# A change to a kernel

A Trainium2 kernel in raw Bass. Each change is traced through the code before it is run; then its result is given, and at the end why.

## The inputs

From the reference program:

~~~python
kernel_name = 'mk_decoder_postln_d1_seqx_r8_77d78c'
~~~

The reference program's inputs, by name, type and shape:

~~~text
x: float32 [64, 128, 128]
ctx_1024: float32 [64, 77, 128]
L0_attn_W_in: float32 [128, 512]
L0_attn_conv_w: float32 [256, 4]
L0_attn_conv_b: float32 [256]
L0_attn_W_x: float32 [256, 96]
L0_attn_W_dt: float32 [64, 256]
L0_attn_b_dt: float32 [256]
L0_attn_A_log: float32 [256, 16]
L0_attn_D: float32 [256]
L0_attn_W_out: float32 [256, 128]
L0_xattn_Wq: float32 [128, 128]
L0_xattn_Wk: float32 [128, 128]
L0_xattn_Wv: float32 [128, 128]
L0_xattn_gru_wih: float32 [384, 128]
L0_xattn_gru_whh: float32 [384, 128]
L0_xattn_gru_bih: float32 [384]
L0_xattn_gru_bhh: float32 [384]
L0_xattn_slot_norm_w: float32 [128]
L0_xattn_input_norm_w: float32 [128]
L0_ffn_Wr: float32 [128, 8]
L0_ffn_br: float32 [8]
L0_ffn_W1: float32 [8, 128, 512]
L0_ffn_W2: float32 [8, 512, 128]
~~~

## The kernel

This version passes the check below. Parts that the changes do not touch are left out, as marked.

~~~python
from contextlib import ExitStack
import concourse.bass as bass
from concourse import mybir
ALU = mybir.AluOpType
ACT = mybir.ActivationFunctionType
F32 = mybir.dt.float32
BF16 = mybir.dt.bfloat16
I32 = mybir.dt.int32
AX_X = mybir.AxisListType.X
P = 128
GB = 4
T = GB * P
# ... lines 13 to 19 left out
def after(count_per_group, k, g):
    return g * count_per_group + (k + 1)
def need(eng, sem, value):
    if isinstance(value, int) and value <= 0:
        return
    eng.wait_ge(sem, value)
# ... lines 26 to 28 left out
def places(nc, stage):
    def sb(name, shape, dt=F32):
        return stage.enter_context(nc.sbuf_tensor(name, shape, dt))
    def psum(name, shape, dt=F32):
        return stage.enter_context(nc.psum_tensor(name, shape, dt))
    def sem(name):
        return stage.enter_context(nc.semaphore(name))
    return sb, psum, sem
def build_program(nc, t, out):
# ... lines 38 to 40 left out
    NS = t["L0_attn_A_log"].shape[1]
    R = t["L0_attn_W_dt"].shape[0]
    C = DI // P
    NG = B // GB
    NT = B * L
    assert L == P and D == P and C == 2 and R + 2 * NS == 96 and T == 512 and NG % 2 == 0
    NE = t["L0_ffn_Wr"].shape[1]
    xs = nc.dram_tensor("sorted_x", [NE * NT + SPARE, XROW], F32).ap()
    with ExitStack() as stack:
        ident = stack.enter_context(nc.sbuf_tensor("ident", [P, P], F32))
# ... lines 51 to 60 left out
        with ExitStack() as first_two:
            M = ctx_in.shape[1]
# ... lines 63 to 69 left out
            with ExitStack() as stage:
                mamba_stage(nc, t, *places(nc, stage), x1T, ident, made, NG, NS, C, R)
            with ExitStack() as stage:
                slot_stage(nc, t, *places(nc, stage), x1T, ident, made, xs, pieces, base, base_start, e_index, NG)
        with ExitStack() as stage:
            expert_stage(nc, t, *places(nc, stage), ident, xs, pieces, base, base_start, e_index, out)
def mamba_stage(nc, t, sb, psum, sem, x1T, ident, made, NG, NS, C, R):
# ... lines 77 to 84 stand in the diff
    SLOTS = 4
    M = t["ctx_1024"].shape[1]
    SCALE = float(P) ** -0.5
    whhT, kq_rows, vw_rows, kq_stored, vw_stored = made
    w_in = sb("w_in", [P, 4 * P])
    w_conv = sb("w_conv", [P, KW, C * P])
# ... lines 91 to 94 left out
    a_neg = sb("a_neg", [P, C, NS])
# ... lines 96 to 101 left out
    eps_col = sb("eps_col", [P, 1])
    x_tok = sb("x_tok", [P, GB, P])
    xdbl = sb("xdbl", [XW, T])
    xb = sb("xb", [P, 2, C, T])
    sz = sb("sz", [P, GB, C * P])
    relu = sb("relu", [P, C, T])
# ... lines 108 to 114 stand in the diff
    state = sb("state", [P, RING, C, T])
    hc = sb("hc", [P, RING, C, T])
    conv_row = hc[:, 1].rearrange("p c t -> p (c t)").rearrange("p (f k) -> p f k", k=KW)
    early = hc[:, 2:4].rearrange("p r c t -> p (r c t)")
    wq, wk, wv = (early[:, k * P:(k + 1) * P] for k in range(3))
    wih, whh, wihT = (early[:, 3 * (k + 1) * P:3 * (k + 2) * P] for k in range(3))
# ... lines 121 to 130 left out
    cent = sb("cent", [P, T])
    sq = sb("sq", [P, T])
    lnv = sq
    bc_dram = nc.dram_tensor("bc_rows", [2, 2, NS, T], F32).ap()
    ps_misc = [psum(f"ps_misc{i}", [P, T]) for i in range(2)]
# ... lines 136 to 144 left out
    b_loaded = [sem(f"b_loaded{s}") for s in range(len(POOL_FEEDS))]
    c_loaded = [sem(f"c_loaded{s}") for s in range(SLOTS)]
    misc_full = sem("misc_full")
    tail_full = sem("tail_full")
    act_pre = sem("act_pre")
    act_tail = sem("act_tail")
    z_full = sem("z_full")
    z_gated = sem("z_gated")
    yt_full = sem("yt_full")
# ... lines 154 to 159 stand in the diff
    state_ready = sem("state_ready")
    hc_ready = sem("hc_ready")
    y_added = sem("y_added")
    yz_ready = sem("yz_ready")
    x1_ready = sem("x1_ready")
    sp_passed = sem("sp_passed")
    pool_done = sem("pool_done")
    s_loaded = sem("s_loaded")
    s_made = sem("s_made")
    s_copied = sem("s_copied")
    ctx_loaded = sem("rows_loaded")
    u_full = sem("unit_full")
# ... lines 172 to 189 stand in the diff
    def apre(name, g):
        return after(len(ACT_PRE), ACT_PRE.index(name), g)
    def atail(name, g):
        return after(len(ACT_TAIL), ACT_TAIL.index(name), g)
    def ppre(name, g):
        return after(len(POOL_PRE), POOL_PRE.index(name), g)
    def unit(name, g):
        return after(len(UNITS), UNITS.index(name), g)
    def fed_count(feeds, g, n):
        return g * len(feeds) + len([m for m in feeds if m <= n])
    def c_value(g, n):
        return (g * 2 + n // 2 // SLOTS + 1) * 16
    def op_bank(g, n, c):
# ... lines 203 to 208 stand in the diff
    def over_c(ap):
        return ap.rearrange("p (o t) -> p o t", o=1).broadcast_to([P, C, T])
    def x_slot(g):
        return x1T[:, bass.ds(g * T, T)]
    block = nc.Block()
    blk = block.__enter__()
    @blk.sync
    def _(sp):
        sp.dma_start(x_tok[:], xv[:, 0]).then_inc(x_loaded, 16)
        for dst, src in [
            (w_in[:], t["L0_attn_W_in"]),
            (conv_row.rearrange("p c k -> p (c k)"), t["L0_attn_conv_w"].rearrange("(o c) k -> o (c k)", o=1).broadcast_to([P, C * P * KW])),
# ... lines 221 to 224 left out
            (a_neg[:], t["L0_attn_A_log"].rearrange("(c p) n -> p c n", p=P)),
# ... lines 226 to 237 left out
        def load_ctx(g):
            need(sp, u_full, unit("P", g - 1))
            sp.dma_start(ctx[:], t["ctx_1024"][g * GB:(g + 1) * GB].rearrange("b m d -> m b d")).then_inc(ctx_loaded, 16)
        def store_kq(g):
            sp.wait_ge(u_read, unit("K", g))
            sp.dma_start(kq_rows[g], kq_out[:]).then_inc(kq_stored, 16)
        def store_vw(g):
            sp.wait_ge(u_read, unit("V1", g))
            sp.dma_start(vw_rows[g, 0:2 * P].rearrange("(k p) f -> p k f", p=P), vw_out[:, 0:2]).then_inc(vw_stored, 16)
            sp.wait_ge(u_read, unit("V2", g))
            sp.dma_start(vw_rows[g, 2 * P:GB * M], vw_out[0:UNIT_ROWS[2], 2]).then_inc(vw_stored, 16)
        load_ctx(0)
        def store_rows(g, par):
            sp.wait_ge(act_pre, apre("dbl", g))
# ... lines 252 to 266 left out
        sp.wait_ge(misc_full, misc("xT", 0))
# ... lines 268 to 272 left out
        def group(g, par, first, last):
            if g + 2 < NG:
                sp.wait_ge(misc_full, misc("xT", g + 1))
# ... lines 276 to 295 left out
    def _(pool):
        pool.memset(ident[:], 0.0).then_inc(consts_pool, 1)
# ... lines 298 to 302 left out
        def prepare(g, par, name):
            if name == "dt":
                pool.wait_ge(act_pre, apre("ln", g))
                pool.tensor_tensor(dt[:, par], relu[:], softp[:], ALU.add).then_inc(pool_pre, 1)
            if name == "dtx":
                need(pool, pool_pre, ppre("dt", g))
                pool.wait_ge(act_pre, apre("xb1", g))
                pool.tensor_tensor(dtx[:, par], dt[:, par], xb[:, par], ALU.mult).then_inc(pool_pre, 1)
            if name == "first":
                pool.wait_ge(pool_pre, ppre("dtx", g))
                pool.sem_inc(pool_done, 1)
                pool.memset(dt[:, par].rearrange("p c (b l) -> p (c b) l", l=P)[:, :, 0:1], HUGE).then_inc(pool_pre, 1)
        def feed(g, par, n):
            s = POOL_FEEDS.index(n)
            pool.wait_ge(b_loaded[s], g * 16 + 16)
            if s == 0:
                pool.wait_ge(pool_pre, ppre("dtx", g))
            need(pool, state_ready, after(U, n * C + C - 1, g) - RING * C)
            pool.tensor_tensor(inp[:, n % RING], dtx[:, par], over_c(b_rows[:, s]), ALU.mult).then_inc(pool_fed, 1)
# ... lines 322 to 324 left out
        def group(g, par, first, last):
            for n in range(NS):
                slot = n // 2 % SLOTS
                pool.wait_ge(state_ready, after(U, n * C + C - 1, g))
                need(pool, y_added, after(NS, n, g) - RING)
                pool.wait_ge(c_loaded[slot], c_value(g, n))
                if first and n == 1:
                    pool.wait_ge(w_scaled, KW)
                if first and n == 2:
                    pool.wait_ge(s_made, 4)
                pool.tensor_tensor(hc[:, n % RING], state[:, n % RING], over_c(c_rows[:, slot, n % 2]), ALU.mult).then_inc(hc_ready, 1)
# ... lines 336 to 344 left out
    def _(act):
        act.wait_ge(w_loaded, 16 * NW)
        act.preload_act_table_set("natural_log_exp_and_others")
        act.activation(a_neg[:], a_neg[:], ACT.Exp).then_inc(a_ready, 1)
        act.wait_ge(a_ready, 1)
        act.mul(a_neg[:], a_neg[:], -1.0).then_inc(a_ready, 1)
        act.wait_ge(a_ready, 2)
        act.wait_ge(consts_pool, 4)
        act.wait_ge(w_scaled, KW)
        def prepare(g, par, name):
            c = int(name[-1]) if name[-1] in "01" else 0
            if name == "xT":
                act.wait_ge(misc_full, misc("xT", g))
                act.copy(x_slot(g), ps_misc[BANK["xT"]][:]).then_inc(act_pre, 1)
            if name in ("xb0", "xb1"):
                if c == 0:
                    need(act, y_added, after(NS, 0, g - 2))
                    need(act, pool_pre, ppre("dtx", g - 2))
                act.wait_ge(misc_full, misc(name, g))
                act.activation(xb[:, par, c], ps_misc[BANK[name]][:], ACT.Silu, bias=conv_b[:, c:c + 1]).then_inc(act_pre, 1)
            if name == "dbl":
                act.wait_ge(misc_full, misc("dbl", g))
                need(act, bc_stored, 16 * g)
                act.copy(xdbl[:], ps_misc[BANK["dbl"]][0:XW]).then_inc(act_pre, 1)
            if name == "BT":
                act.wait_ge(misc_full, misc("BT", g))
                need(act, dve_fed, fed_count(DVE_FEEDS, g - 1, -1))
                act.copy(b_tok[:, par], ps_misc[BANK["BT"]][:, 0:GB * XW].rearrange("p (b w) -> p b w", w=XW)[:, :, R:R + NS]).then_inc(act_pre, 1)
            if name in ("relu0", "relu1"):
                act.wait_ge(misc_full, misc(f"dt{c}", g))
                need(act, pool_pre, ppre("dt", g - 1))
                act.activation(relu[:, c], ps_misc[BANK[f"dt{c}"]][:], ACT.Relu, bias=b_dt[:, c:c + 1]).then_inc(act_pre, 1)
            if name in ("abs0", "abs1"):
                act.activation(softp[:, c], ps_misc[BANK[f"dt{c}"]][:], ACT.Abs, bias=b_dt[:, c:c + 1]).then_inc(act_pre, 1)
            if name == "exp":
                act.wait_ge(act_pre, apre("abs1", g))
                act.activation(softp[:], softp[:], ACT.Exp, scale=-1.0).then_inc(act_pre, 1)
# ... lines 382 to 387 stand in the diff
                act.wait_ge(z_full, after(2, k, g))
                act.activation(sz[:, 2 * k:2 * k + 2].rearrange("p b f -> p (b f)"), ps_misc[BANK[f"z{k}"]][:], ACT.Silu).then_inc(z_gated, 1)
        def turned(g, c):
            act.wait_ge(yt_full, after(C, c, g))
            if c == 0:
                need(act, tail_full, after(2, 0, g - 1))
            act.copy(yzT[:, c], ps_misc[BANK[f"y{c}"]][:]).then_inc(yt_read, 1)
        def centred(g):
            act.wait_ge(tail_full, after(2, 0, g))
            need(act, x1_ready, g)
            act.copy(cent[:], ps_misc[BANK["out"]][:]).then_inc(act_tail, 1)
            act.activation(sq[:], ps_misc[BANK["out"]][:], ACT.Square).then_inc(act_tail, 1)
        def log_variance(g):
            act.wait_ge(tail_full, after(2, 1, g))
# ... lines 402 to 408 stand in the diff
            if name == "P":
                act.copy(ctxT[:], bank[:, 0:GB * M]).then_inc(u_read, 1)
            elif name == "K":
                need(act, kq_stored, 16 * g)
                act.activation(kq_out[:], bank[:, 0:GB * M], ACT.Copy, scale=w_slot[:, 0:1]).then_inc(u_read, 1)
            else:
                k = int(name[1])
                need(act, vw_stored, 32 * g)
                act.copy(vw_out[0:UNIT_ROWS[k], k], bank[0:UNIT_ROWS[k], 0:3 * P]).then_inc(u_read, 1)
# ... lines 418 to 425 stand in the diff
        prepare(0, 0, "xb1")
        act.preload_act_table_set("natural_log_exp_and_others")
        for name in ("dbl", "BT", "relu0", "abs0", "relu1", "abs1", "exp", "ln"):
            prepare(0, 0, name)
        act.wait_ge(s_loaded, 16 * 7)
        act.mul(w_slot[:], w_slot[:], SCALE).then_inc(s_copied, 1)
        act.wait_ge(s_made, 1)
        act.copy(wihT, ps_y[:, 0:2].rearrange("p b c d -> p (b c d)")[:, 0:3 * P]).then_inc(s_copied, 1)
        act.wait_ge(s_made, 2)
        act.copy(whhT[:], ps_y[:, 2:4].rearrange("p b c d -> p (b c d)")[:, 0:3 * P]).then_inc(s_copied, 1)
        act.wait_ge(s_made, 3)
        act.activation(kq_w[:], ps_op[2][:, 0:P], ACT.Copy, scale=w_input[:, 0:1]).then_inc(s_copied, 1)
        act.wait_ge(s_made, 4)
        act.activation(vw_w[:], ps_op[1][:, 0:3 * P], ACT.Copy, scale=w_input[:, 0:1]).then_inc(s_copied, 1)
# ... lines 440 to 452 stand in the diff
                        prepare(g + 1, 1 - par, "xb0")
# ... lines 454 to 473 stand in the diff
        centred(NG - 1)
        log_variance(NG - 1)
        root(NG - 1)
    @blk.vector
    def _(dve):
        dve.wait_ge(w_loaded, 16 * NW)
        dve.wait_ge(consts_pool, 4)
        for k in range(KW):
            dve.tensor_tensor(w_conv[:, k], w_in[:, 0:C * P], conv_row[:, :, k], ALU.mult).then_inc(w_scaled, 1)
        dve.tensor_scalar_add(centre[:], ident[:], -1.0 / P).then_inc(w_scaled, 1)
        for c in range(C):
            dve.tensor_scalar(d_diag[:, c], ident[:], d_col[:, c:c + 1], None, ALU.mult).then_inc(w_scaled, 1)
        dve.wait_ge(w_scaled, KW + 3)
        dve.tensor_reduce(w_mean[:], w_out[:], AX_X, ALU.add).then_inc(w_scaled, 1)
        dve.wait_ge(w_scaled, KW + 4)
        dve.tensor_scalar_mul(w_mean[:], w_mean[:], 1.0 / P).then_inc(w_scaled, 1)
        dve.wait_ge(w_scaled, KW + 5)
        for c in range(C):
            dve.tensor_scalar(w_out[:, c], w_out[:, c], w_mean[:, c:c + 1], None, ALU.subtract).then_inc(w_scaled, 1)
        def gated(g):
            dve.wait_ge(y_added, after(NS, NS - 1, g))
            need(dve, tail_full, after(2, 0, g - 1))
            dve.wait_ge(z_gated, after(2, 1, g))
            dve.tensor_tensor(yz[:].rearrange("p b c d -> p (b c d)"), ps_y[:].rearrange("p b c d -> p (b c d)"),
# ... lines 498 to 504 stand in the diff
            dve.wait_ge(b_spread, fed_count(DVE_FEEDS, g, n))
            need(dve, state_ready, after(U, n * C + C - 1, g) - RING * C)
            dve.tensor_tensor(inp[:, n % RING], dtx[:, par], over_c(ps_b[:]), ALU.mult).then_inc(dve_fed, 1)
# ... lines 508 to 519 stand in the diff
                if n + 1 in DVE_FEEDS:
                    feed(g, par, n + 1)
                elif n == NS - 1 and not last:
                    feed(g + 1, 1 - par, 0)
                scan(g, par, n, 0)
                scan(g, par, n, 1)
                if not first and n == 3:
                    gated(g - 1)
                if not first and n == 12:
                    normed(g - 1)
        over_groups(group)
        gated(NG - 1)
        normed(NG - 1)
    @blk.tensor
# ... lines 534 to 545 stand in the diff
                c = int(name[2])
# ... lines 547 to 555 stand in the diff
                for c in range(C):
                    ins = pe.matmul(bank[0:XW], w_x[:, c], xb[:, par, c], start=c == 0, stop=c == C - 1)
            if name == "BT":
                pe.wait_ge(act_pre, apre("dbl", g))
                for b in range(GB):
                    ins = pe.transpose(bank[:, b * XW:(b + 1) * XW], xdbl[:, b * P:(b + 1) * P], ident[0:XW, 0:XW])
            if name in ("dt0", "dt1"):
                c = int(name[2])
# ... lines 564 to 573 stand in the diff
                pe.wait_ge(act_pre, apre(f"xb{k}", g + 1))
# ... lines 575 to 589 stand in the diff
            else:
                pe.wait_ge(yt_read, after(C, 0, g))
            for b in range(GB):
                ins = pe.transpose(ps_misc[BANK[f"y{c}"]][:, b * P:(b + 1) * P], yz[:, b, c], ident[:])
# ... lines 594 to 610 stand in the diff
            bank = ps_misc[BANK[name]]
            if name == "P":
                pe.wait_ge(ctx_loaded, 16 * g + 16)
                if last:
                    pe.wait_ge(z_gated, after(2, 1, g))
                else:
                    pe.wait_ge(act_pre, apre("abs1", g + 1))
                for b in range(GB):
# ... lines 619 to 625 stand in the diff
                pe.wait_ge(u_read, unit(UNITS[UNITS.index(name) - 1], g))
                ins = pe.matmul(bank[0:UNIT_ROWS[k], 0:3 * P], ctxT[:, k * P:k * P + UNIT_ROWS[k]], vw_w[:], start=True, stop=True)
            ins.then_inc(u_full, 1)
        def start_y(g, par):
            need(pe, yz_ready, g)
            for b in range(GB):
                for c in range(C):
                    pe.matmul(ps_y[:, b, c], xb[:, par, c, b * P:(b + 1) * P], d_diag[:, c], start=b % 2 == 0 and c == 0, stop=False, skip_group_check=True)
        def add_y(g, par, n):
            pe.wait_ge(hc_ready, after(NS, n, g))
            for b in range(GB):
                for c in range(C):
                    ins = pe.matmul(ps_y[:, b, c], hc[:, n % RING, c, b * P:(b + 1) * P], ident[:], start=False, stop=n == NS - 1,
                                    is_transpose=True, skip_group_check=True)
            ins.then_inc(y_added, 1)
        def spread_b(g, par, n):
            if n == 0:
                pe.wait_ge(act_pre, apre("BT", g))
            need(pe, dve_fed, fed_count(DVE_FEEDS, g, n) - 1)
# ... lines 645 to 654 stand in the diff
        for j, w in enumerate((wih, whh)):
            for k in range(3):
                ins = pe.transpose(ps_y[:, 2 * j:2 * j + 2].rearrange("p b c d -> p (b c) d")[:, k], w[:, k * P:(k + 1) * P], ident[:])
            ins.then_inc(s_made, 1)
        pe.matmul(ps_op[2][:, 0:P], wk, wq, start=True, stop=True).then_inc(s_made, 1)
# ... lines 660 to 704 stand in the diff
ITERS = 3
def slot_stage(nc, t, sb, psum, sem, x1T, ident, made, xs, pieces, base, base_start, e_index, NG):
    M = t["ctx_1024"].shape[1]
    NQ = NG // 2
    SCALE = float(P) ** -0.5
    RING = 8
# ... lines 711 to 720 left out
    place_of = {unit: n for n, unit in enumerate(units)}
# ... lines 722 to 744 left out
    sq = [sb(f"sq{k}", [P, T]) for k in range(2)]
# ... lines 746 to 755 left out
    at = [sb(f"at{k}", [M, T]) for k in range(2)]
# ... lines 757 to 778 left out
    which = [sb(f"which{k}", [P, GB]) for k in range(FOUR)]
# ... lines 780 to 827 left out
    u_read = sem("u_read")
# ... lines 829 to 950 left out
    def _(pool):
# ... lines 952 to 979 left out
        def root(n):
            pool.wait_ge(meaned, n + 1)
            pool.tensor_tensor(rs[n % 2][:], ms[n % 2][:], m_half[:], ALU.pow).then_inc(rooted, 1)
        def halve(n):
            wait_h(pool, n)
            need(pool, state_made, ev(STATE, "keep", n - 2))
            pool.tensor_scalar(half[n % 2][:], h_in(n), 0.5, None, ALU.mult).then_inc(halved, 1)
        def residual(g):
            hold(pool, state_made, ev(STATE, "h", place_of[g, ITERS - 1]), passed2[1])
            need(pool, u_full, g - 1)
            pool.tensor_tensor(res2[g % 2][:], h[g % RING][:], x1T[:, g * T:(g + 1) * T], ALU.add).then_inc(summed, 1)
        def over_e(ap):
            return ap.rearrange("p (b o) -> p b o", o=1).broadcast_to([P, GB, NE])
        def logits(g):
# ... lines 994 to 999 left out
            pool.tensor_tensor(lg[k][:], tok[k][:, :, P:], over_e(rstd2[k][:]), ALU.mult).then_inc(logits_made, 1)
            hold(pool, logits_made, ev(LOGITS, "scaled", g), passed2[1])
            pool.tensor_tensor(lg[k][:], lg[k][:], b_r[:].rearrange("p (o e) -> p o e", o=1).broadcast_to([P, GB, NE]), ALU.add).then_inc(logits_made, 1)
# ... lines 1003 to 1012 left out
        def labels(g):
            k = g % 2
            hold(pool, choice_made, ev(CHOICE, "top", g), passed2[1])
            pool.tensor_scalar(row[k][:, :, P], top[g % FOUR][:], 0.5, 0.5, ALU.mult, ALU.add).then_inc(labels_made, 1)
# ... lines 1017 to 1019 left out
        def last_labels(g):
            k, r = g % 2, kept_row(g)
            hold(pool, choice_made, ev(CHOICE, "top", g), passed2[1])
            pool.tensor_scalar(row[r][:, :, P], top[g % FOUR][:], 0.5, 0.5, ALU.mult, ALU.add).then_inc(last_rows[k], 1)
# ... lines 1024 to 1070 left out
    def _(act):
        def sum_ctx(g, batches):
# ... lines 1073 to 1075 left out
            for b in batches:
                act.activation(ctx_sq[:, k, b], ctx[:, k, b], ACT.Square, scale=SCALE, accum_out=ctx_ss[:, k, b:b + 1]).then_inc(ctx_sumsq[k], 1)
        def square(n):
            wait_h(act, n)
            need(act, ssq_full, n - 1)
            act.activation(sq[n % 2][:], h_in(n), ACT.Square).then_inc(squared, 1)
        def copy_scores(n):
            act.wait_ge(scores_full, n + 1)
            act.copy(sc[n % 2][:], ps_s[0:M]).then_inc(scored, 1)
        def exps(n):
# ... lines 1086 to 1088 left out
            for b in range(GB):
                act.activation(ex[p][0:M, b * P:(b + 1) * P], sc[p][:, b * P:(b + 1) * P], ACT.Exp,
                               bias=nmx[p][:, b:b + 1], scale=ctx_r[:, g % RING, b:b + 1], accum_out=se[p][:, b:b + 1]).then_inc(exped, 1)
        def gate_hn(n):
            act.wait_ge(hn_full, n + 1)
            need(act, reset_done, n)
            act.activation(hnb[:], ps_hn[:], ACT.Identity, bias=bias[:, 2:3], scale=0.5).then_inc(hn_read, 1)
        def gate_r(n):
            act.wait_ge(r_full, n + 1)
            act.activation(tr[:], ps_r[:], ACT.Tanh, bias=bias[:, 0:1], scale=0.5).then_inc(r_read, 1)
        def gate_z(n):
            act.wait_ge(z_full, n + 1)
            need(act, state_made, ev(STATE, "mix", n - 1))
            act.activation(tz[:], ps_z[:], ACT.Tanh, bias=bias[:, 1:2], scale=0.5).then_inc(z_read, 1)
# ... lines 1103 to 1105 left out
        def read_u(g, part):
            act.wait_ge(u_full, g + 1)
            need(act, rows_done, g - FOUR + 1)
            bank = ps_u if part == 0 else ps_rs
            act.copy(tok[g % FOUR][:, 2 * part:2 * part + 2].rearrange("p b d -> p (b d)"), bank[:, 0:2 * (P + NE)]).then_inc(u_read, 1)
        def route_tanh(g):
# ... lines 1112 to 1115 left out
            act.activation(route[g % FOUR][:], lg[g % FOUR][:], ACT.Tanh, scale=0.5).then_inc(routed, 1)
# ... lines 1117 to 1151 left out
    def _(dve):
# ... lines 1153 to 1155 left out
        def maxima(n):
# ... lines 1157 to 1160 left out
            dve.tensor_tensor(sc[p][:], sc[p][:], ps_rs[0:M], ALU.mult).then_inc(maxima_made, 1)
# ... lines 1162 to 1166 left out
            dve.scalar_tensor_tensor(nmx[p][:], mx[p][:], -1.0, ctx_r[:, g % RING], ALU.mult, ALU.mult).then_inc(maxima_made, 1)
        def normaliser(n):
# ... lines 1169 to 1173 left out
            dve.tensor_tensor(rser[p][:], rse[p][0:M], ctx_r[:, g % RING], ALU.mult).then_inc(inverse_made, 1)
# ... lines 1175 to 1185 left out
        def reset(n):
            dve.wait_ge(hn_read, n + 1)
            dve.wait_ge(r_read, n + 1)
            dve.scalar_tensor_tensor(rh[:], tr[:], 1.0, hnb[:], ALU.add, ALU.mult).then_inc(reset_done, 1)
        def new_in(n):
            dve.wait_ge(reset_done, n + 1)
            dve.wait_ge(xn_full, n + 1)
            dve.tensor_tensor(pre[:], rh[:], ps_xn[:], ALU.add).then_inc(pre_done, 1)
        def kept(n):
            dve.wait_ge(z_read, n + 1)
            dve.wait_ge(halved, n + 1)
            dve.scalar_tensor_tensor(keep[:], tz[:], 1.0, half[n % 2][:], ALU.add, ALU.mult).then_inc(state_made, 1)
        def mixed(n):
            dve.wait_ge(new_read, n + 1)
            dve.scalar_tensor_tensor(mix[:], tz[:], 1.0, nn[:], ALU.subtract, ALU.mult).then_inc(state_made, 1)
        def new_h(n):
# ... lines 1202 to 1205 left out
            dve.scalar_tensor_tensor(h[g % RING][:], mix[:], -0.5, keep[:], ALU.mult, ALU.add).then_inc(state_made, 1)
        def end_residual(g):
            dve.wait_ge(u_full, g - 1)
            dve.wait_ge(state_made, ev(STATE, "h", place_of[g, ITERS - 1]))
            dve.tensor_tensor(res2[g % 2][:], h[g % RING][:], x1T[:, g * T:(g + 1) * T], ALU.add).then_inc(end_summed, 1)
        def statistics(g):
            k = g % FOUR
            dve.wait_ge(u_read, 2 * g + 2)
# ... lines 1214 to 1228 left out
        def end_scaled(g):
            k = g % FOUR
            dve.wait_ge(end_rooted, g - END + 1)
            dve.tensor_tensor(lg[k][:], tok[k][:, :, P:], over_e(rstd2[k][:]), ALU.mult).then_inc(end_logits, 1)
            hold(dve, end_logits, ev(END_LOGITS, "scaled", g - END), passed2[0])
            dve.tensor_tensor(lg[k][:], lg[k][:], over_b(b_r[:]), ALU.add).then_inc(end_logits, 1)
# ... lines 1235 to 1244 left out
        def highest(g):
# ... lines 1246 to 1251 left out
            dve.scalar_tensor_tensor(cand[k][:], cand[k][:], float(NE), over_b(e_index[:]), ALU.mult, ALU.add).then_inc(choice_made, 1)
            hold(dve, choice_made, ev(CHOICE, "cand", g), passed2[0])
            dve.tensor_reduce(which[k][:], cand[k][:], AX_X, ALU.min).then_inc(choice_made, 1)
        def chosen_expert(g):
# ... lines 1256 to 1260 left out
            dve.tensor_tensor_scan(upto[k][:].rearrange(flat), carry[:].rearrange(flat), hot[k][:].rearrange(flat), 0.0, ALU.mult, ALU.add).then_inc(choice_made, 1)
        def ranks(g):
# ... lines 1263 to 1266 left out
            dve.tensor_tensor(place[k][:], ranked, base[:].rearrange("p (e o) -> p e o", o=1).broadcast_to([P, NE, GB]), ALU.add).then_inc(ranks_made, 1)
# ... lines 1268 to 1338 left out
    def _(pe):
        made_u = [0]
        made_counts = [0]
        def make_u(g, n):
# ... lines 1343 to 1350 left out
            for b in range(GB):
                at_col = (b % 2) * (P + NE)
                bank = ps_u if b < 2 else ps_rs
# ... lines 1354 to 1460 left out
def expert_stage(nc, t, sb, psum, sem, ident, xs, pieces, base, base_start, e_index, out):
# ... lines 1462 to 1563 left out
    def _(pool):
# ... lines 1565 to 1574 left out
        def root(j, buf, pair):
            pool.wait_ge(veps_done, pair + 1)
            w = width(j)
            pool.tensor_tensor(rstd3[:, buf:buf + w], veps3[:, buf:buf + w], m_half3[:, 0:w], ALU.pow).then_inc(rooted3, 1)
# ... lines 1579 to 1592 left out
    def _(act):
# ... lines 1594 to 1600 left out
        def tile(j, buf, turn, half):
# ... lines 1602 to 1608 left out
            if within(j, 5):
                last, last_turn = earlier(buf, turn, 5)
# ... lines 1611 to 1613 left out
    def _(dve):
# ... lines 1615 to 1670 left out
        def tile(j, buf, turn, half):
# ... lines 1672 to 1675 left out
            if within(j, 3):
                last, last_turn = earlier(buf, turn, 3)
# ... lines 1678 to 1738 left out
~~~

## The check

Each version is built for the chip and then run in the instruction-level simulator with its race detector on. The run must end, and the outputs must be finite and agree with the reference within bounds. A version can fail by a data race, a semaphore race, a deadlock, NaN or inf, wrong values, a read of memory that it has not written, or a refusal by the build. The simulator fills memory that was never written with NaN and refuses most reads of bytes that still belong to an earlier tile.

## Change 1, to the kernel above

~~~diff
--- before.py
+++ after.py
@@ -77,8 +77,13 @@
     KW = t["L0_attn_conv_w"].shape[1]
     XW = R + 2 * NS
     U = NS * C
-    POOL_FEEDS = [1, 6, 9, 13]
-    DVE_FEEDS = [n for n in range(NS) if n not in POOL_FEEDS]
+    SIDE = [3, 6, 7, 11, 14]
+    POOL_FEEDS = [1, 5, 9]
+    DVE_FEEDS = [n for n in range(NS) if n not in POOL_FEEDS and n not in SIDE]
+    DIRECT = [n for n in range(NS) if n not in SIDE]
+    DECAYS = {n: [n + 1] for n in range(NS)}
+    DECAYS.update({2: [3, 6], 4: [5, 7], 5: [], 6: []})
+    SCALED = {0: 3, 2: 6, 3: 7, 7: 11, 12: 14}
     RING = 4
     OPS = 3
     PAIRS = NS // 2
@@ -108,7 +113,10 @@
     softp = sb("softp", [P, C, T])
     dt = sb("dt", [P, 2, C, T])
     dtx = sb("dtx", [P, 2, C, T])
+    dtxT = sb("dtxT", [P, GB, C, P])
     b_tok = sb("b_tok", [P, 2, GB, NS])
+    inpT = sb("inpT", [P, 2, GB, C * P])
+    da_side = sb("da_side", [P, 2, C, T])
     b_rows = sb("b_rows", [P, len(POOL_FEEDS), T])
     c_rows = sb("c_rows", [P, SLOTS, 2, T])
     inp = sb("inp", [P, RING, C, T])
@@ -154,6 +162,9 @@
     yt_read = sem("yt_read")
     pool_pre = sem("pool_pre")
     da_ready = sem("da_ready")
+    side_da = sem("side_da")
+    side_scaled = sem("side_scaled")
+    side_full = sem("side_full")
     b_spread = sem("b_spread")
     dve_fed = sem("dve_fed")
     pool_fed = sem("pool_fed")
@@ -172,18 +183,20 @@
     u_read = sem("unit_read")
     xv = t["x"].rearrange("(g b) l d -> l g b d", b=GB)
     NW = 9
-    MISC_PRE = ["xT", "xb0", "xb1", "dbl", "BT", "dt0", "dt1"]
+    MISC_PRE = ["xT", "xb0", "xb1", "dbl", "BT", "dt0", "dt1", "t0", "t1"]
     UNITS = ["P", "K", "V0", "V1", "V2"]
     UNIT_ROWS = [min(P, GB * M - k * P) for k in range(3)]
-    PE_UNIT = {9: "P", 10: "K", 11: "V0", 12: "V1", 13: "V2"}
-    ACT_UNIT = {10: "P", 11: "K", 12: "V0", 13: "V1", 14: "V2"}
     BANK = {"P": 1, "K": 0, "V0": 0, "V1": 0, "V2": 0, "xT": 1, "z0": 0, "z1": 1, "xb0": 0, "xb1": 1, "dbl": 1, "BT": 1,
-            "y0": 0, "y1": 0, "dt0": 0, "dt1": 1, "out": 0, "var": 1}
-    ACT_PRE = ["xT", "xb0", "xb1", "dbl", "BT", "relu0", "abs0", "relu1", "abs1", "exp", "ln"]
+            "y0": 0, "y1": 0, "dt0": 0, "dt1": 1, "t0": 1, "t1": 1, "out": 0, "var": 1}
+    ACT_PRE = ["xT", "xb0", "xb1", "dbl", "BT", "relu0", "abs0", "relu1", "abs1", "exp", "ln", "t0", "t1"]
     ACT_TAIL = ["cent", "sq", "lnv", "rstd"]
     POOL_PRE = ["dt", "dtx", "first"]
-    PE_SLOT = {0: ["xb0"], 1: ["xb1"], 5: ["dbl"], 6: ["BT"], 7: ["dt0", "dt1"]}
-    ACT_SLOT = {0: ["xT"], 5: ["dbl"], 6: ["BT"], 8: ["relu0", "abs0", "relu1", "abs1"], 9: ["exp", "ln"]}
+    PE_SLOT = {0: ["xb0", "xb0+"], 1: ["xb1"], 2: ["xb1+"], 5: ["z0", "z1"], 6: ["dbl"], 7: ["BT", "dt0", "dt1"], 9: ["y0", "P", "y1"],
+               10: ["out"], 11: ["K"], 12: ["var", "V0"], 13: ["V1", "t0"], 14: ["V2", "t1"], 15: ["xT"]}
+    ACT_MID = {0: ["xT"], 6: ["dbl"], 7: ["BT"], 9: ["y0"], 10: ["y1", "P"], 12: ["K"], 13: ["lnv"], 14: ["V1"], 15: ["V2"]}
+    ACT_END = {8: ["relu0", "abs0", "relu1", "abs1"], 9: ["exp", "ln"], 11: ["cent"], 13: ["rstd", "V0"], 14: ["t0"], 15: ["t1"]}
+    Y_ADDS = {n: [n - 2] for n in range(NS)}
+    Y_ADDS.update({2: [], 3: [], 4: [0], 5: [1, 2], 6: [3, 4], 7: [5]})
     POOL_SLOT = {10: ["dt"], 11: ["dtx", "first"]}
     def misc(name, g):
         return after(len(MISC_PRE), MISC_PRE.index(name), g)
@@ -203,6 +216,8 @@
         return ps_op[(g * U + n * C + c) % OPS]
     def op_free(g, n, c):
         return g * U + n * C + c - OPS + 1
+    def side_at(g, n):
+        return g * len(SIDE) + SIDE.index(n)
     def over_groups(group):
         for g in range(NG):
             group(g, g % 2, g == 0, g == NG - 1)
@@ -382,6 +397,9 @@
             if name == "ln":
                 act.wait_ge(act_pre, apre("exp", g))
                 act.activation(softp[:], softp[:], ACT.Ln, bias=1.0).then_inc(act_pre, 1)
+            if name in ("t0", "t1"):
+                act.wait_ge(misc_full, misc(name, g))
+                act.copy(dtxT[:, :, c], ps_misc[BANK[name]][:].rearrange("p (b d) -> p b d", d=P)).then_inc(act_pre, 1)
         def gates(g):
             need(act, yz_ready, g)
             for k in range(2):
@@ -402,7 +420,7 @@
             act.activation(lnv[:], ps_misc[BANK["var"]][:], ACT.Ln, bias=eps_col[:, 0:1], scale=1.0 / P).then_inc(act_tail, 1)
         def root(g):
             act.wait_ge(act_tail, atail("lnv", g))
-            act.activation(ps_misc[BANK["var"]][:], lnv[:], ACT.Exp, scale=-0.5).then_inc(act_tail, 1)
+            act.activation(lnv[:], lnv[:], ACT.Exp, scale=-0.5).then_inc(act_tail, 1)
         def read_unit(g, name):
             act.wait_ge(u_full, unit(name, g))
             bank = ps_misc[BANK[name]]
@@ -418,8 +436,22 @@
         def decay(g, par, n, c):
             if n == 0 and c == 0:
                 act.wait_ge(pool_pre, ppre("first", g))
-            need(act, state_ready, op_free(g, n, c))
-            act.activation(op_bank(g, n, c)[:], dt[:, par, c], ACT.Exp, scale=a_neg[:, c, n:n + 1]).then_inc(da_ready, 1)
+            if n in SIDE:
+                at = side_at(g, n)
+                if at >= 2:
+                    old_g, old = divmod(at - 2, len(SIDE))
+                    act.wait_ge(state_ready, after(U, SIDE[old] * C + c, old_g))
+                act.activation(da_side[:, at % 2, c], dt[:, par, c], ACT.Exp, scale=a_neg[:, c, n:n + 1]).then_inc(side_da, 1)
+            else:
+                need(act, state_ready, op_free(g, n, c))
+                act.activation(op_bank(g, n, c)[:], dt[:, par, c], ACT.Exp, scale=a_neg[:, c, n:n + 1]).then_inc(da_ready, 1)
+        def scaled(g, par, n):
+            at = side_at(g, n)
+            act.wait_ge(act_pre, apre("t1", g))
+            need(act, side_full, (at - 1) * C)
+            for b in range(GB):
+                ins = act.activation(inpT[:, at % 2, b], dtxT[:, b].rearrange("p c d -> p (c d)"), ACT.Copy, scale=b_tok[:, par, b, n:n + 1])
+            ins.then_inc(side_scaled, 1)
         prepare(0, 0, "xT")
         act.preload_act_table_set("silu_and_others")
         prepare(0, 0, "xb0")
@@ -440,13 +472,34 @@
         act.wait_ge(s_copied, 5)
         decay(0, 0, 0, 0)
         decay(0, 0, 0, 1)
+        prepare(0, 0, "t0")
+        prepare(0, 0, "t1")
+        def item(g, par, first, last, name):
+            if name in ACT_PRE:
+                if not last:
+                    prepare(g + 1, 1 - par, name)
+            elif name in UNITS:
+                read_unit(g, name)
+            elif not first:
+                if name in ("y0", "y1"):
+                    turned(g - 1, int(name[1]))
+                if name == "cent":
+                    centred(g - 1)
+                if name == "lnv":
+                    log_variance(g - 1)
+                if name == "rstd":
+                    root(g - 1)
         def group(g, par, first, last):
             for n in range(NS):
                 for c in range(C):
-                    if n < NS - 1:
-                        decay(g, par, n + 1, c)
-                    elif not last:
-                        decay(g + 1, 1 - par, 0, c)
+                    for m in DECAYS[n]:
+                        if m < NS:
+                            decay(g, par, m, c)
+                        elif not last:
+                            decay(g + 1, 1 - par, 0, c)
+                    if c == 0:
+                        for name in ACT_MID.get(n, []):
+                            item(g, par, first, last, name)
                 if n == 4:
                     act.preload_act_table_set("silu_and_others")
                     if not last:
@@ -454,20 +507,10 @@
                         prepare(g + 1, 1 - par, "xb1")
                     gates(g)
                     act.preload_act_table_set("natural_log_exp_and_others")
-                if not first and n == 5:
-                    turned(g - 1, 0)
-                if not first and n == 6:
-                    turned(g - 1, 1)
-                if not last:
-                    for name in ACT_SLOT.get(n, []):
-                        prepare(g + 1, 1 - par, name)
-                if not first and n == 10:
-                    centred(g - 1)
-                if n in ACT_UNIT:
-                    read_unit(g, ACT_UNIT[n])
-                if not first and n == 11:
-                    log_variance(g - 1)
-                    root(g - 1)
+                if n in SCALED:
+                    scaled(g, par, SCALED[n])
+                for name in ACT_END.get(n, []):
+                    item(g, par, first, last, name)
         over_groups(group)
         turned(NG - 1, 0)
         turned(NG - 1, 1)
@@ -498,7 +541,7 @@
                               sz[:].rearrange("p b f -> p (b f)"), ALU.mult).then_inc(yz_ready, 1)
         def normed(g):
             dve.wait_ge(act_tail, atail("rstd", g))
-            dve.tensor_tensor(x_slot(g), cent[:], ps_misc[BANK["var"]][:], ALU.mult).then_inc(x1_ready, 1)
+            dve.tensor_tensor(x_slot(g), cent[:], lnv[:], ALU.mult).then_inc(x1_ready, 1)
         def feed(g, par, n):
             if n == 0:
                 dve.wait_ge(pool_pre, ppre("dtx", g))
@@ -508,12 +551,19 @@
         def scan(g, par, n, c):
             if c == 0:
                 need(dve, hc_ready, after(NS, n, g) - RING)
-            dve.wait_ge(da_ready, after(U, n * C + c, g))
-            if c == 0 and n in POOL_FEEDS:
-                dve.wait_ge(pool_fed, fed_count(POOL_FEEDS, g, n))
-            if c == 0 and n in DVE_FEEDS:
-                dve.wait_ge(dve_fed, fed_count(DVE_FEEDS, g, n))
-            dve.tensor_tensor_scan(state[:, n % RING, c], op_bank(g, n, c)[:], inp[:, n % RING, c], 0.0, ALU.mult, ALU.add).then_inc(state_ready, 1)
+            if n in SIDE:
+                at = side_at(g, n)
+                dve.wait_ge(side_da, at * C + c + 1)
+                dve.wait_ge(side_full, at * C + c + 1)
+                decays, inputs = da_side[:, at % 2, c], op_bank(g, n, c)[:]
+            else:
+                dve.wait_ge(da_ready, after(len(DIRECT) * C, DIRECT.index(n) * C + c, g))
+                if c == 0 and n in POOL_FEEDS:
+                    dve.wait_ge(pool_fed, fed_count(POOL_FEEDS, g, n))
+                if c == 0 and n in DVE_FEEDS:
+                    dve.wait_ge(dve_fed, fed_count(DVE_FEEDS, g, n))
+                decays, inputs = op_bank(g, n, c)[:], inp[:, n % RING, c]
+            dve.tensor_tensor_scan(state[:, n % RING, c], decays, inputs, 0.0, ALU.mult, ALU.add).then_inc(state_ready, 1)
         feed(0, 0, 0)
         def group(g, par, first, last):
             for n in range(NS):
@@ -534,12 +584,11 @@
     def _(pe):
         pe.wait_ge(consts_pool, 4)
         def fill_misc(g, par, name):
-            bank = ps_misc[BANK[name]]
+            bank = ps_misc[BANK[name[0:3]]]
             blocks = bank[:].rearrange("p (b l) -> p b l", l=P)
             if name == "xT":
                 pe.wait_ge(x_loaded, 16 * g + 16)
-                need(pe, act_pre, apre("abs1", g - 1))
-                need(pe, x1_ready, g - 2)
+                need(pe, act_pre, apre("t1", g - 1))
                 for b in range(GB):
                     ins = pe.transpose(bank[:, b * P:(b + 1) * P], x_tok[:, b], ident[:])
             if name in ("xb0", "xb1"):
@@ -547,9 +596,15 @@
                 pe.wait_ge(act_pre, apre("xT", g))
                 if c == 0:
                     need(pe, u_read, unit("V2", g - 2))
-                for s in range(KW):
+                for s in range(KW // 2):
+                    pe.matmul(blocks[:, :, s:], w_conv[:, KW - 1 - s, c * P:(c + 1) * P],
+                              x_slot(g).rearrange("p (b l) -> p b l", l=P)[:, :, 0:P - s], start=s == 0, stop=False)
+                return
+            if name in ("xb0+", "xb1+"):
+                c = int(name[2])
+                for s in range(KW // 2, KW):
                     ins = pe.matmul(blocks[:, :, s:], w_conv[:, KW - 1 - s, c * P:(c + 1) * P],
-                                    x_slot(g).rearrange("p (b l) -> p b l", l=P)[:, :, 0:P - s], start=s == 0, stop=s == KW - 1)
+                                    x_slot(g).rearrange("p (b l) -> p b l", l=P)[:, :, 0:P - s], start=False, stop=s == KW - 1)
             if name == "dbl":
                 pe.wait_ge(act_pre, apre("xb1", g))
                 need(pe, z_gated, after(2, 1, g - 1))
@@ -564,10 +619,20 @@
                 if c == 0:
                     pe.wait_ge(act_pre, apre("dbl", g))
                     need(pe, z_gated, after(2, 0, g - 1))
-                    need(pe, yt_read, after(C, 1, g - 2))
                 else:
                     pe.wait_ge(act_pre, apre("BT", g))
                 ins = pe.matmul(bank[:], w_dt[:, c * P:(c + 1) * P], xdbl[0:R], start=True, stop=True)
+            if name in ("t0", "t1"):
+                c = int(name[1])
+                if c == 0:
+                    pe.wait_ge(pool_pre, ppre("dtx", g))
+                    need(pe, u_read, unit("P", g - 1))
+                    if g > 1:
+                        pe.wait_ge(act_tail, atail("lnv", g - 2))
+                else:
+                    pe.wait_ge(act_pre, apre("t0", g))
+                for b in range(GB):
+                    ins = pe.transpose(bank[:, b * P:(b + 1) * P], dtx[:, par, c, b * P:(b + 1) * P], ident[:])
             ins.then_inc(misc_full, 1)
         def fill_z(g, k, last):
             if not last:
@@ -575,15 +640,17 @@
             elif k == 0:
                 pe.wait_ge(u_read, unit("V2", g - 1))
             else:
-                pe.wait_ge(x1_ready, g - 1)
+                pe.wait_ge(act_pre, apre("t1", g))
             for b in range(2):
                 at = (g * GB + 2 * k + b) * P
                 ins = pe.matmul(ps_misc[BANK[f"z{k}"]][:, b * C * P:(b + 1) * C * P], x1T[:, at:at + P], w_in[:, C * P:], start=True, stop=True)
             ins.then_inc(z_full, 1)
-        def turn_y(g, c, last):
+        def turn_y(g, c):
             if c == 0:
                 pe.wait_ge(yz_ready, g + 1)
-                if g < NG - 1:
+                if g + 2 < NG:
+                    pe.wait_ge(act_pre, apre("abs0", g + 2))
+                elif g + 1 < NG:
                     pe.wait_ge(z_gated, after(2, 0, g + 1))
                 else:
                     pe.wait_ge(u_read, unit("V2", g))
@@ -594,17 +661,13 @@
             ins.then_inc(yt_full, 1)
         def project(g):
             pe.wait_ge(yt_read, after(C, 1, g))
-            if g + 2 < NG:
-                pe.wait_ge(act_pre, apre("abs0", g + 2))
             bank = ps_misc[BANK["out"]]
             for c in range(C):
                 pe.matmul(bank[:], w_out[:, c], yzT[:, c], start=c == 0, stop=False)
             pe.matmul(bank[:], centre[:], x_slot(g), start=False, stop=True).then_inc(tail_full, 1)
         def variance(g):
             pe.wait_ge(act_tail, atail("sq", g))
-            if g == NG - 1:
-                pe.wait_ge(x1_ready, g)
-            else:
+            if g < NG - 1:
                 pe.wait_ge(u_read, unit("P", g + 1))
             pe.matmul(ps_misc[BANK["var"]][:], all_one[:], sq[:], start=True, stop=True).then_inc(tail_full, 1)
         def fill_unit(g, name, last):
@@ -619,7 +682,10 @@
                     ins = pe.transpose(bank[:, b * M:(b + 1) * M], ctx[:, b], ident[0:M, 0:M])
             elif name == "K":
                 pe.wait_ge(u_read, unit("P", g))
-                need(pe, act_tail, atail("sq", g - 1))
+                if g > 0:
+                    pe.wait_ge(act_tail, atail("sq", g - 1))
+                else:
+                    pe.wait_ge(act_pre, apre("abs0", 1))
                 ins = pe.matmul(bank[:, 0:GB * M], kq_w[:], ctxT[:], start=True, stop=True)
             else:
                 k = int(name[1])
@@ -645,10 +711,17 @@
             for b in range(GB):
                 ins = pe.transpose(ps_b[:, b * P:(b + 1) * P], b_tok[:, par, b, n:n + 1].broadcast_to([P, P]), ident[:])
             ins.then_inc(b_spread, 1)
+        def side_input(g, n, c):
+            at = side_at(g, n)
+            pe.wait_ge(side_scaled, at + 1)
+            pe.wait_ge(state_ready, op_free(g, n, c))
+            for b in range(GB):
+                ins = pe.transpose(op_bank(g, n, c)[:, b * P:(b + 1) * P], inpT[:, at % 2, b, c * P:(c + 1) * P], ident[:])
+            ins.then_inc(side_full, 1)
         fill_misc(0, 0, "xT")
         pe.wait_ge(w_loaded, 16 * NW)
         pe.wait_ge(w_scaled, KW)
-        for name in ("xb0", "xb1", "dbl", "BT", "dt0", "dt1"):
+        for name in ("xb0", "xb0+", "xb1", "xb1+", "dbl", "BT", "dt0", "dt1"):
             fill_misc(0, 0, name)
         pe.wait_ge(w_scaled, KW + 7)
         pe.wait_ge(s_loaded, 16 * 7)
@@ -660,45 +733,53 @@
         pe.wait_ge(s_copied, 2)
         pe.matmul(ps_op[1][:, 0:3 * P], wv, wihT, start=True, stop=True).then_inc(s_made, 1)
         spread_b(0, 0, 0)
+        pe.wait_ge(act_pre, apre("abs1", 0))
+        fill_misc(0, 0, "t0")
+        fill_misc(0, 0, "t1")
         fill_misc(1, 1, "xT")
         pe.wait_ge(s_copied, 5)
         def group(g, par, first, last):
             for n in range(NS):
+                if n + 1 in SIDE:
+                    side_input(g, n + 1, 0)
                 if n + 2 in DVE_FEEDS:
                     spread_b(g, par, n + 2)
                 elif n + 2 == NS and not last:
                     spread_b(g + 1, 1 - par, 0)
-                if n == 4:
-                    fill_z(g, 0, last)
-                    fill_z(g, 1, last)
-                if n < 2 and not first:
-                    add_y(g - 1, 1 - par, NS - 2 + n)
-                if n == 4:
-                    start_y(g, par)
-                    add_y(g, par, 0)
-                    add_y(g, par, 1)
-                if n == 5:
-                    add_y(g, par, 2)
-                if n >= 5:
-                    add_y(g, par, n - 2)
-                if not first and n in (5, 6):
-                    turn_y(g - 1, n - 5, last)
-                if not last:
-                    for name in PE_SLOT.get(n, []):
+                if n + 1 in SIDE:
+                    side_input(g, n + 1, 1)
+                for k in Y_ADDS[n]:
+                    if k < 0:
+                        if not first:
+                            add_y(g - 1, 1 - par, NS + k)
+                        continue
+                    if k == 0:
+                        start_y(g, par)
+                    add_y(g, par, k)
+                for name in PE_SLOT.get(n, []):
+                    if name in UNITS:
+                        fill_unit(g, name, last)
+                    elif name in ("z0", "z1"):
+                        fill_z(g, int(name[1]), last)
+                    elif name == "xT":
+                        if g + 2 < NG:
+                            fill_misc(g + 2, par, name)
+                    elif name in ("y0", "y1"):
+                        if not first:
+                            turn_y(g - 1, int(name[1]))
+                    elif name == "out":
+                        if not first:
+                            project(g - 1)
+                    elif name == "var":
+                        if not first:
+                            variance(g - 1)
+                    elif not last:
                         fill_misc(g + 1, 1 - par, name)
-                if not first and n == 9:
-                    project(g - 1)
-                if not first and n == 10:
-                    variance(g - 1)
-                if n in PE_UNIT:
-                    fill_unit(g, PE_UNIT[n], last)
-                if n == NS - 1 and g + 2 < NG:
-                    fill_misc(g + 2, par, "xT")
         over_groups(group)
         add_y(NG - 1, 1, NS - 2)
         add_y(NG - 1, 1, NS - 1)
-        turn_y(NG - 1, 0, True)
-        turn_y(NG - 1, 1, True)
+        turn_y(NG - 1, 0)
+        turn_y(NG - 1, 1)
         project(NG - 1)
         variance(NG - 1)
     block.__exit__(None, None, None)
~~~

### Trace

1. The hunks, in order.
   - Feeds: POOL_FEEDS becomes 1, 5, 9. SIDE = 3, 6, 7, 11, 14. DECAYS and SCALED give the issue order on ScalarE.
   - SBUF: new `dtxT`, `inpT`, `da_side`; `b_rows` drops from four slots to three.
   - Semaphores: new `side_da`, `side_scaled`, `side_full`.
   - Tables: MISC_PRE and ACT_PRE gain t0 and t1 (bank 1). PE_SLOT, ACT_MID, ACT_END and Y_ADDS replace the old tables.
   - ScalarE: `prepare` for t0/t1, `root` into `lnv`, `decay` split in two, `scaled`, `item`, a new `group`.
   - VectorE: `normed` reads `lnv`; `scan` gets a side branch.
   - TensorE: the convolution is split in halves; waits change in xT, z, y, out, var and K; `side_input` is new; `group` is rewritten.

2. Sizes. The slot tables run to 15 and the `NS - 1` tests fit NS = 16, so U = 32 and DIRECT holds 11 entries. New SBUF per partition is 4 KiB for `dtxT`, 8 KiB for `inpT` and 8 KiB for `da_side`, less 2 KiB of `b_rows`: 18 KiB net. The total cannot be formed because allocations are left out.

3. Operand legality. A side scan reads `da_side` (SBUF) and `op_bank` (PSUM), a single PSUM tensor input, within the limit the Trainium skill's PSUM page sets for VectorE. `side_input` transposes fp32 SBUF into PSUM. `scaled` reads SBUF with a [P,1] scale. All are legal.

4. `da_ready`. It is incremented only for direct n. With NS = 16 the direct order issued is 1, 2, 4, 5, 8, 9, 10, 12, 13, 15, then 0 of the next group, with 0 of group 0 in the prologue. Both halves of each n are adjacent among direct increments: at n = 4 the order is 5c0, 7c0, 5c1, 7c1, and the 7s go to `side_da`. The wait `after(len(DIRECT) * C, DIRECT.index(n) * C + c, g)` matches.

5. `side_da`. Does the same hold? The wait is `dve.wait_ge(side_da, at * C + c + 1)`, which assumes the order 3c0, 3c1, 6c0, 6c1. The issuing loop is `for c in range(C): for m in DECAYS[n]: decay(g, par, m, c)` with `DECAYS[2] = [3, 6]`. At n = 2, g = 0:
   - c = 0: 3c0 takes `side_da` to 1, then 6c0 takes it to 2.
   - c = 1: 3c1 takes it to 3, then 6c1 to 4.
   The scan of n = 3, c = 1 has at = 0, so it waits for 2. The increment of 6c0 meets that. It then reads `da_side[:, 0, 1]`, which 3c1 writes and signals only at 3.

6. Does another wait cover 3c1?
   - The scan also waits `side_full` >= 2. That comes from `side_input(0, 3, 1)`, which waits `side_scaled` >= 1 and `state_ready` >= 7 - 2 = 5. `scaled(0, 0, 3)` is issued at ScalarE's n = 0, before any decay of n = 3.
   - VectorE reaches the scan through `feed(g, par, 4)`, fed by `spread_b(4)`. That waits on `b_spread`, `state_ready` and `dve_fed`, none derived from 3c1.
   - `need(dve, hc_ready, after(NS, 3, g) - RING)` is zero or less at g = 0; later it names products of the previous group.
   - The last `da_ready` wait before it is for 2c1, issued on ScalarE before 3c0.
   Nothing orders the write of `da_side[:, 0, 1]` before the read.

7. Other groups. at(3) = 5g, and the wait is 10g + 2, again the count of 6c0. From g = 1, the preceding 6c0 waits only on the scan of 14 c0 in the group before, which does not help. The same gap recurs in every group. For 6 itself, c0 waits for 3 (3c1 done, hence 6c0 issued and finished before it) and c1 waits for 4, so both are covered. 7, 11 and 14 have their two halves adjacent and match.

8. The write side of `da_side`. at >= 2 waits for the scan two places back at the same c. 7c0 (at = 2) waits for scan 3c0; this covers the slot's previous reader.

9. `side_scaled` and `side_full`. `scaled` is issued as 3, 6, 7, 11, 14, matching at. Slot reuse waits `(at - 1) * C`, both halves of at - 2. For at = 2 that is 2, raised by `side_input(3, 1)` in TensorE's n = 2. TensorE reaches it on `state_ready` 5, before ScalarE's n = 3 blocks anything it needs. No cycle.

10. op banks. n = 3 uses indices 6 and 7. `op_free` is 4 for index 6, so ops 0 to 3 are scanned, and op 3 was bank 0's last user. 8c0 (index 16) waits for 14, all of n = 6. These close.

11. Misc banks. `xT` dropped its `x1_ready` wait because `root` no longer writes bank 1. t0 waits for `lnv` of g - 2 and P of g - 1, bank 1's previous readers, and t1 waits for t0's read. K at g = 0 waits `abs0` of group 1. Counts run in the MISC_PRE order, since `xb0` and `xb1` return without an increment and `xb0+`, `xb1+` raise it.

12. Tail order. VectorE's `normed(g - 1)` at n = 12 needs `rstd`, issued at ScalarE's n = 13 end. ScalarE gets there needing scans up to 12c0 (13c1 has index 27, free at 25), which precede `normed`. TensorE's variance at slot 12 needs P and sq, both earlier. No deadlock. `sq` rewrite in `centred` waits `x1_ready`, so the `lnv` read closes.

13. `dtxT` rewrite by t0 follows `scaled` of 14 through TensorE: `side_input` of 14 waits `side_scaled` before t0 fills the bank, and the rewrite waits `misc_full`; readers are on the same engine. This is far weaker a concern than step 5.

14. Weighing. The ordering fault in step 5 is present on every schedule: VectorE's wait for the second half of n = 3 is satisfied by the first half of n = 6. ScalarE may often run ahead, so values may come out right, but the access pair stays unordered and the detector should report it. Increments of `side_da` all come from ScalarE in queue order, so the fault concerns the data rather than the semaphore. A read of NaN in unwritten `da_side` is the second possibility. The forecast is a data race on `da_side`, between ScalarE's decay 3c1 and VectorE's scan.

Verdict before the run: it fails with a data race (chance of passing: 6 in 100).

### Result

The version failed with a data race.

~~~text
RaceCondition: Single-core race (core 0)
READ(da_side) without proper synchronization with prior op WRITE(da_side) which is Activation instruction #34, but this READ is only synchronized with Activation instructions through #33.
Prior Instruction I-2188 : ACT Activation out=[dt.float32@da_side_set+512:[[2048, 128], [1, 512]]] in=[dt.float32@dt_set+512:[[2048, 128], [1, 512]], 0, dt.float32@a_neg_set+19:[[32, 128], [1, 1]], 0] func=ActivationFunctionType.Exp  update:S[side_da]++1
Current Instruction I-4710 : DVE TensorScalarPtr wait:S[side_full]>=2 out=[dt.float32@state_set+3584:[[4096, 128], [1, 512]]] in=[dt.float32@da_side_set+512:[[2048, 128], [1, 512]], 0, dt.float32@ps_op1_set:[[512, 128], [1, 512]]] op0=AluOpType.mult reverse0=False op1=AluOpType.add reverse1=False apply_transpose=False is_tensor_scalar_addr=False is_scalar_tensor_tensor=True is_tensor_tensor_scan=True negate_second_output=False  update:S[state_ready]++1
~~~

## Trying a fix

Step 5 found it: Activation #34, writing `da_side_set+512`, is 3c1. VectorE's scan waits `side_da` >= 2, reaching only #33, 6c0. The repair can count each half by issue order; deriving that from `DECAYS` keeps the intended schedule. Printed `da_ready` and `side_full` waits already match theirs.

~~~diff
--- before.py
+++ after.py
@@ -85,4 +85,5 @@
     DECAYS.update({2: [3, 6], 4: [5, 7], 5: [], 6: []})
     SCALED = {0: 3, 2: 6, 3: 7, 7: 11, 12: 14}
+    SIDE_DECAYS = [(m, c) for n in range(NS) for c in range(C) for m in DECAYS[n] if m in SIDE]
     RING = 4
     OPS = 3
@@ -554,5 +555,5 @@
             if n in SIDE:
                 at = side_at(g, n)
-                dve.wait_ge(side_da, at * C + c + 1)
+                dve.wait_ge(side_da, after(len(SIDE_DECAYS), SIDE_DECAYS.index((n, c)), g))
                 dve.wait_ge(side_full, at * C + c + 1)
                 decays, inputs = da_side[:, at % 2, c], op_bank(g, n, c)[:]
~~~

The list gives 1, 3, 2, 4 for 3c0, 3c1, 6c0, 6c1, then 5 to 10, with ten increments per group, so every scan counts its own write. 3c1 now also waits for 6c0, whose only wait is the older scan of 14c0; no cycle follows. Space and engine order are unchanged. Bank handovers and slot reuse recount cleanly; the remaining risk is a fault the first stop hid, perhaps in left-out lines. Chance of passing: 85 in 100.

The patched version passed the check.

The run is consistent with each scan in every group now waiting for its own half's count, and the detector finds no second fault; the patched version was not run on a chip. It cures the fault and keeps every part of the change. The forecast's "3c1 now also waits for 6c0" is wrong: the old count of 2 already waited for 6c0. The scan of 6c0 drops from 3 to 2. The printed lines show no other place to mend.

## Why change 1 failed

The deciding rule comes from the code: a counted wait covers only the increments issued up to that count. Before the change all decays raised `da_ready`, each n's two halves adjacent, so `after(U, n * C + c, g)` named the right one.

The Trainium skill's overview says engines run in parallel and synchronize only through semaphores, so a chip could read stale decays too; whether timing hides it is not run.

The trace in hindsight. The verdict before the run was right. Step 5 decided it, and step 6 ruled out other cover; both hold. Recounted: `side_full` >= 2 with `op_free` 5 for n = 3, c = 1; 10g + 2 in later groups; 13c1 at index 27, free at 25. The failing run settles steps 5 and 6 for group 0; in later groups the gap stays a derivation, since that run stopped at the first race. The doubts closed in steps 9 to 13 lie in code that the patched version leaves alone, and its passing run is consistent with them. Step 2's SBUF total rested on left-out allocations; both versions were built. Step 1's list of changed waits is incomplete: `dt0` also drops its `yt_read` wait. That does not touch the verdict.

To carry over. When a loop over several items is nested inside a loop over halves and all raise one semaphore, list the increments in issue order and compare each with the index formula that the waiting engine uses.
